# A change to a kernel

A Trainium2 kernel in raw Bass for eight cores. Each change is traced through the code before it is run; then its result is given, and at the end why.

## The inputs

From the reference program:

~~~python
kernel_name = 'mk_seq_postln_d1_jaxref_1024_dc3b3a'
def setup_inputs(seed: int = 0):
    np.random.seed(seed)
    _w = jnp.asarray
    def _L0_attn_setup():
        import jax, jax.numpy as jnp
        import numpy as np
        B, T, DIM, H = (2, 2048, 1024, 16)
        HD = DIM // H
        def _custom_softmax(a):
            a = jnp.clip(a, -100.0, 100.0)
            m = jnp.max(a, axis=-1, keepdims=True)
            e = jnp.exp(a - m)
            p = e / (jnp.sum(e, axis=-1, keepdims=True) + 1e-06)
            p = p + 1e-08
            return p / jnp.sum(p, axis=-1, keepdims=True)
        key = jax.random.key(seed)
        k1, k2, k3 = jax.random.split(key, 3)
        x = jax.random.normal(k1, (B, T, DIM), dtype=jnp.float32)
        w_qkv = jax.random.normal(k2, (3 * DIM, DIM), dtype=jnp.float32) / np.sqrt(DIM)
        w_proj = jax.random.normal(k3, (DIM, DIM), dtype=jnp.float32) / np.sqrt(DIM)
        return {'x': x, 'w_qkv': w_qkv, 'w_proj': w_proj}
    _L0_attn_in = _L0_attn_setup()
    def _L0_ffn_setup():
        import jax, jax.numpy as jnp
        import numpy as np
        D_MODEL, D_FF, RANK = (1024, 4096, 256)
        B, S = (4, 4096)
        key = jax.random.key(seed)
        ks = jax.random.split(key, 7)
        return {'x': jax.random.normal(ks[0], (B, S, D_MODEL), dtype=jnp.float32), 'U1': jax.random.normal(ks[1], (D_MODEL, RANK), dtype=jnp.float32) * 0.02, 'V1': jax.random.normal(ks[2], (RANK, D_FF), dtype=jnp.float32) * 0.02, 'b1': jnp.zeros((D_FF,), dtype=jnp.float32), 'U2': jax.random.normal(ks[3], (D_FF, RANK), dtype=jnp.float32) * 0.02, 'V2': jax.random.normal(ks[4], (RANK, D_MODEL), dtype=jnp.float32) * 0.02, 'b2': jnp.zeros((D_MODEL,), dtype=jnp.float32)}
    _L0_ffn_in = _L0_ffn_setup()
    _d = {
        "L0_attn_x": _L0_attn_in["x"],
        "L0_attn_w_qkv": _L0_attn_in["w_qkv"],
        "L0_attn_w_proj": _L0_attn_in["w_proj"],
        "L0_ffn_U1": _L0_ffn_in["U1"],
        "L0_ffn_V1": _L0_ffn_in["V1"],
        "L0_ffn_b1": _L0_ffn_in["b1"],
        "L0_ffn_U2": _L0_ffn_in["U2"],
        "L0_ffn_V2": _L0_ffn_in["V2"],
        "L0_ffn_b2": _L0_ffn_in["b2"],
    }
    _x0 = _d["L0_attn_x"]
    _d["L0_attn_x"] = jax.random.normal(jax.random.fold_in(jax.random.key(seed), 1), (8, 2048, 1024), dtype=_x0.dtype)
    del _x0
    return _d
~~~

## The kernel

This version passes the check below. Parts that the changes do not touch are left out, as marked.

~~~python
from contextlib import ExitStack
import numpy as np
import concourse.bass as bass
import concourse.mybir as mybir
from concourse.bass_utils import run_bass_kernel_spmd
F32 = mybir.dt.float32
BF16 = mybir.dt.bfloat16
AF = mybir.ActivationFunctionType
ALU = mybir.AluOpType
AX = mybir.AxisListType
T = 2048
D = 1024
RK = 256
NCC = 8
NP = 8
NCH = 4
CH = 512
SC = 0.125
EPS = 1e-5
ACONST = 1.0 + 2048e-8
BCONST = 2048e-14
KAPPA = 1e-6 - BCONST / ACONST
MASKVAL = -1.0e30
NPT = 8
NNM = 3
RESHAPE = 180
FILLED = 750
EMPTIED = 350
BY_ACT = ("qk", "v", "cv", "st", "h", "tr")
BY_DVE = ("md", "mr", "ms", "mf", "nm", "vs", "pj", "u1", "q2", "v2")
HALVED = ("v", "cv", "pj", "u1", "q2")
ONE_BANK = ("qk", "nm", "vs", "h")
LAST = NCH - 1
def width(c, j):
    return CH - max(0, 128 * (j - 4 * c))
def score_steps():
    out = [("nm", 0, 0)]
    for c in range(NCH):
        for p in range(NP):
            for j in range(4 * c + 4):
                out.append(("st", p, c, j))
                if j == 4 * c + 1:
                    nxt = (p + 1, c) if p < NP - 1 else (0, c + 1)
                    if nxt[1] < NCH:
                        out.append(("nm",) + nxt)
    return out
def value_steps():
    out = []
    for c in range(NCH):
        for p in range(NP):
            out += [("av", p, c, j) for j in range(4 * c + 4)] + [("e1", p, c)]
    return out
def maximum_steps():
    out = []
    for c in range(NCH):
        for p in range(NP):
            out += [("mf", p, c, ii, kc) for ii in range(4) for kc in range(c)]
            out += [("md", p, c), ("mr", p, c), ("ms", p, c)]
    return out
def projection_steps():
    out = []
    for ps in (range(0, 4), range(4, 8)):
        for c in range(2):
            out += [("qk", p, c, w) for p in ps for w in range(2)]
    out += [("v", tt, hf) for tt in range(8) for hf in range(2)]
    for c in range(2, 4):
        out += [("qk", p, c, w) for p in range(NP) for w in range(2)]
        out += [("vs",)] * (c == 2)
        out += [("v", tt, hf) for tt in range(4 * c, 4 * c + 4) for hf in range(2)]
        out += [("cv", hf) for hf in range(2)] * (c == 2)
    return out
def tail_steps():
    out = []
    for c in range(NCH):
        out += [("pj", 4 * c + t, hf) for t in range(4) for hf in range(2)]
        out += [("tr", 4 * c + t) for t in range(4)]
        out += [("u1", c, rt) for rt in range(2)]
        if c < LAST:
            for g in range(4):
                out += [("h", c, 8 * g + f) for f in range(8)]
                out += [("q2", c, g, rt) for rt in range(2)]
        else:
            for ft in range(32 + 4):
                if ft < 32:
                    out.append(("h", c, ft))
                if ft >= 4:
                    out.append(("ql", c, ft - 4))
            out.append(("qe",))
        out += [("v2", 4 * c + t) for t in range(4)]
    return out
def shape(s):
    if s[0] in ("st", "mf", "mr", "ms"):
        return "rows"
    return "columns" if s[0] in ("av", "nm") else "whole"
def pe_cols(s):
    k = s[0]
    if k in ("qk", "v", "pj", "q2", "u1", "cv"):
        return 4096
    if k in ("st", "av"):
        return 2 * width(s[2], s[3])
    return {"h": 1024, "ql": 1024, "v2": 2048, "tr": 1100, "md": 1536 + RESHAPE, "vs": 4000,
            "nm": 1024, "mf": 512, "mr": 512, "ms": 256, "qe": 0}[k]
def drain_cols(s):
    k = s[0]
    if k == "st":
        return 2 * width(s[2], s[3]) * 1.98 + 400
    return {"qk": 1420, "v": 2440, "cv": 2440, "h": 1640, "md": 2900, "mr": 3260, "ms": 2230,
            "mf": 2900, "nm": 1570, "vs": 1000, "pj": 6930, "tr": 2840, "u1": 2900, "q2": 2900,
            "v2": 6930}[k]
AHEAD, CAP = 750, 750
IDLE = {"ACT": 0.25, "DVE": 0.4, None: 0.0}
WEIGHT = {"tail": 900, "value": 600, "score": 1200, "maximum": 800, "projection": 400}
def order():
    streams = [tail_steps(), value_steps(), score_steps(), maximum_steps(), projection_steps()]
    weight = [WEIGHT[k] for k in ("tail", "value", "score", "maximum", "projection")]
    at = [0] * len(streams)
    end = {}
    busy = {"PE": 0.0, "ACT": 0.0, "DVE": 0.0, "POOL": 0.0}
# ... lines 119 to 126 left out
    sts = [x for x in score_steps() if x[0] == "st"]
    nst = {s: n for n, s in enumerate(sts)}
    never = float("inf")
    def got(*names):
        return max(end.get(n, never) for n in names)
    def ready(s):
# ... lines 133 to 159 left out
                if n >= 0:
                    r = max(r, got(("e2", n % 8, n // 8)))
            return r
        if k == "pj":
            return max(got(("e2", 7, s[1] // 4)), got(("ld", 2)), got(("xc", s[1])) - 4096)
        if k == "tr":
            return got(("n1", s[1]), ("pj", s[1] // 4 * 4 + 3, 1))
        if k == "u1":
            return got(("tr", 4 * s[1] + 3))
        if k == "h":
            r = got(("u1", s[1], 1))
            if s[1] < LAST and s[2] >= 8:
                r = max(r, got(("q2", s[1], s[2] // 8 - 1, 1)))
            if s[1] == LAST and s[2] >= 8:
                r = max(r, got(("ql", s[1], s[2] - 8)))
            return r
        if k == "q2":
            return got(("h", s[1], 8 * s[2] + 7))
        if k == "ql":
            return got(("h", s[1], s[2]))
        if k == "qe":
            return got(("ql", LAST, 31))
        if k == "v2":
            return got(("q2", s[1] // 4, 3, 1)) if s[1] // 4 < LAST else got(("qe",))
        raise ValueError(k)
    def place(step, eng, since, cols):
        later.append((since, eng, cols, step))
    def follow(s):
        k = s[0]
        if k == "e1":
            place(("e2",) + s[1:], "DVE", end[s], 1800)
        elif k == "pj" and s[2] == 1:
            place(("l1", s[1]), "ACT", end[s], 1500)
        elif k == "v2":
            place(("l2", s[1]), "ACT", end[s], 1500)
        elif k == "l1":
            place(("n1", s[1]), "DVE", end[s], 1900)
        elif k == "n1":
            place(("nb", s[1]), "DVE", end[s], 1900)
        elif k == "l2":
            place(("n2", s[1]), "DVE", end[s], 1900)
        elif k == "n2" and s[1] < 12:
            place(("xc", s[1] + 4), "POOL", end[s] + 30000, 5600)
        elif k == "v" and s[1:] == (7, 1):
# ... lines 204 to 210 left out
    def flush(now):
        for entry in list(later):
            since, eng, cols, s = entry
            if since <= max(now, busy.get(eng, 0.0)):
                later.remove(entry)
                if eng == "SP":
                    end[s] = since + cols
                else:
                    busy[eng] = max(busy[eng], since) + cols
                    end[s] = busy[eng] + EMPTIED
                out.append(s)
                follow(s)
    for c in range(NCH):
        place(("xs", c), "DVE", arrive["x", c], 10000)
    gelu = False
    last = None
    while any(at[i] < len(x) for i, x in enumerate(streams)) or later:
# ... lines 228 to 262 left out
        _, i, s, eng, t, need = best
# ... lines 264 to 267 left out
        end[s] = busy["PE"]
        if need:
            banks[s[:-1] if s[0] in HALVED else s] = need
            for b in need:
                bank[b] = never
        if s[0] == "h":
            if s[1] < LAST and s[2] % 8 == 0 or s[2] == 0:
                busy["ACT"] += 3000
            gelu = s[1] < LAST and s[2] % 8 < 7 or s[1] == LAST and s[2] < 31
        if s[0] == "qe":
            busy["DVE"] = max(busy["DVE"], end[s] + FILLED) + 3000
            end[s] = busy["DVE"] + EMPTIED
        if eng and not (s[0] in HALVED and s[-1] == 0):
            busy[eng] = max(busy[eng], busy["PE"] + FILLED) + drain_cols(s)
            end[s] = busy[eng] + EMPTIED
            for b in banks[s[:-1] if s[0] in HALVED else s]:
                bank[b] = end[s]
            if s[0] == "st" and s[3] >= 4 * s[2]:
                busy["POOL"] = max(busy["POOL"], busy["ACT"] + EMPTIED) + 1000
                end[("sel",) + s[1:]] = busy["POOL"] + EMPTIED
        follow(s)
    return out, banks
def build_nc():
    nc = bass.Bass("TRN2", target_bir_lowering=False)
    i_xc = nc.dram_tensor("xc", [NCH * 128, NCC * CH], F32, kind="ExternalInput").ap()
    i_xr = nc.dram_tensor("xr", [T, D], F32, kind="ExternalInput").ap()
    i_wqk = nc.dram_tensor("wqk", [NP * 128, 2048], F32, kind="ExternalInput").ap()
    i_wv = nc.dram_tensor("wv", [2 * 128, 4096], F32, kind="ExternalInput").ap()
    i_wp = nc.dram_tensor("wp", [128, 8192], F32, kind="ExternalInput").ap()
    i_u1 = nc.dram_tensor("u1", [128, 2048], F32, kind="ExternalInput").ap()
    i_w12 = nc.dram_tensor("w12", [4 * 128, 4096], F32, kind="ExternalInput").ap()
    i_v2 = nc.dram_tensor("v2", [128, 2048], F32, kind="ExternalInput").ap()
    i_b1 = nc.dram_tensor("b1h", [128, 32], F32, kind="ExternalInput").ap()
    i_b2 = nc.dram_tensor("b2r", [1, D], F32, kind="ExternalInput").ap()
    o_out = nc.dram_tensor("out", [T, D], F32, kind="ExternalOutput").ap()
    w12_16 = nc.dram_tensor("w12_16", [4 * 128, 4096], BF16).ap()
    stack = ExitStack()
    def alloc(st, name, shape, dt):
        return st.enter_context(nc.sbuf_tensor(name, shape, dt))
    def sem(name):
        return stack.enter_context(nc.semaphore(name))
    q_all = alloc(stack, "q_all", [128, NP * T], BF16)
    k_all = alloc(stack, "k_all", [128, NP * T], BF16)
# ... lines 311 to 315 left out
    M_TL = alloc(stack, "M_TL", [128, 128], BF16)
# ... lines 317 to 326 left out
    b1_sb = alloc(stack, "b1_sb", [128, 32], F32)
    st6 = alloc(stack, "st6", [128, 48], F32)
    mv = alloc(stack, "mv", [128, 8], F32)
    rst = alloc(stack, "rst", [128, 4], F32)
    grpB = ExitStack()
    x_bf = alloc(grpB, "x_bf", [128, NCH * 4096], BF16)
    wqk_bf = alloc(grpB, "wqk_bf", [128, NP * 2048], BF16)
    wv_bf = alloc(grpB, "wv_bf", [128, 8192], BF16)
    grpB.close()
    grpD = ExitStack()
    wp16 = alloc(grpD, "wp16", [128, 8192], BF16)
    u1_bf = alloc(grpD, "u1_bf", [128, 2048], BF16)
    cvb = alloc(grpD, "cvb", [128, D], F32)
    w12 = [alloc(grpD, f"w12_{i}", [128, 4096], BF16) for i in range(2)]
    xr = [alloc(grpD, f"xr{i}", [128, D], F32) for i in range(4)]
    b2b = alloc(grpD, "b2b", [128, D], F32)
    P_bf = alloc(grpD, "P_bf", [128, 1024], BF16)
    Q_bf = alloc(grpD, "Q_bf", [128, 1024], BF16)
    H_bf = alloc(grpD, "H_bf", [128, 8 * CH], BF16)
    Q_f = alloc(grpD, "Q_f", [128, 1024], F32)
    v2_bf = alloc(grpD, "v2_bf", [128, 2048], BF16)
    PU = stack.enter_context(nc.psum_tensor("PU", [128, 3072], F32))
    AVP = stack.enter_context(nc.psum_tensor("AVP", [128, 1024], F32))
# ... lines 350 to 363 left out
    s_unit = sem("s_unit")
    s_ua = sem("s_ua")
    s_ud = sem("s_ud")
# ... lines 367 to 373 left out
    s_o = sem("s_o")
    s_xc = sem("s_xc")
    s_bn = sem("s_bn")
    s_mv = sem("s_mv")
    s_lv = sem("s_lv")
    s_rs = sem("s_rs")
    s_n1 = sem("s_n1")
    s_nb = sem("s_nb")
    s_ql = sem("s_ql")
    s_qe = sem("s_qe")
    s_th = sem("s_th")
    s_xb = sem("s_xb")
    s_n2 = sem("s_n2")
    steps, banks = order()
    unit = {}
    emptied = {}
    holder = [None] * 6
    before = {}
    n_of = {"ACT": 0, "DVE": 0}
    index = {k: {} for k in ("st", "av", "sel", "e1", "nm", "l", "ms", "mr", "ql")}
    for s in steps:
        eng = "ACT" if s[0] in BY_ACT else "DVE" if s[0] in BY_DVE else None
        name = s[:-1] if s[0] in HALVED else s
        if eng and not (s[0] in HALVED and s[-1] == 1):
# ... lines 398 to 403 left out
        if eng and not (s[0] in HALVED and s[-1] == 0):
# ... lines 405 to 417 left out
    for cs in ((0, 1), (2,)):
        used[cs] = max(n for x, n in unit.items()
                       if x[0] == "qk" and x[2] in cs or x[0] == "v" and x[1] // 4 in cs)
    last_qkv = max(n for x, n in unit.items() if x[0] in ("qk", "v", "vs"))
    def col(name, n=0):
        return 512 * banks[name][n]
    def both(name, w=512, a=0):
        lo = 512 * banks[name][0]
        return PU[:, lo:lo + 1024].rearrange("q (b w) -> q b w", b=2)[:, :, a:w]
    def q(p, a, b):
        return q_all[:, T * p + a:T * p + b]
    def k(p, a, b):
        return k_all[:, T * p + a:T * p + b]
    def pe(e):
        def free(name):
            for eng, count in before[name].items():
                e.wait_ge(s_ua if eng == "ACT" else s_ud, count)
        def scores(s, p, i, a, b, off):
            for h in range(2):
                r, lo = 64 * h, col(s, h) + off
                mm = e.matmul(PU[:, lo:lo + b - a], q(p, 128 * i, 128 * i + 128)[r:r + 64, :],
                              k(p, a, b)[r:r + 64, :], start=True, stop=True)
            return mm
        e.wait_ge(s_msk, 4)
        e.wait_ge(s_cst, 4)
        for s in steps:
# ... lines 444 to 624 left out
            elif kind == "q2":
# ... lines 626 to 635 left out
                                  stop=(fl == 7))
                if rt == 1:
                    mm.then_inc(s_unit, 1)
            elif kind == "ql":
                _, c, ft = s
                n, fl = 4 * c + ft // 8, ft % 8
                if ft == 0:
                    e.wait_ge(s_o, 8 * NCH)
                e.wait_ge(s_ua, emptied["h", c, ft])
                for rt in range(2):
                    o = 2048 + 256 * fl + 128 * rt
                    mm = e.matmul(AVP[:, 512 * rt:512 * rt + 512], w12[n % 2][:, o:o + 128],
                                  H_bf[:, 512 * fl:512 * fl + 512], start=(ft == 0),
                                  stop=(ft == 31), skip_group_check=True)
                mm.then_inc(s_ql, 1)
            elif kind == "v2":
                tt = s[1]
                free(s)
                e.wait_ge(s_v2w, 16)
                if tt // 4 < LAST:
                    e.wait_ge(s_ud, emptied["q2", tt // 4, 3])
                else:
                    e.wait_ge(s_qe, 1)
                for hf in range(2):
                    lo = col(s, hf)
                    for rt in range(2):
                        o = 512 * rt + 128 * (tt % 4)
                        mm = e.matmul(PU[:, lo:lo + 512], Q_bf[:, o:o + 128],
                                      v2_bf[:, 1024 * rt + 512 * hf:1024 * rt + 512 * hf + 512],
                                      start=(rt == 0), stop=(rt == 1))
                mm.then_inc(s_unit, 1)
    def dve(e):
        e.memset(c64[:, :], 1.0 / 64).then_inc(s_cst, 1)
        e.memset(ones64[:, :], 1.0).then_inc(s_cst, 1)
# ... lines 670 to 674 left out
        def partial(p):
            return mxs[p % 2][:, :].rearrange("q (h i n) -> q h i n", h=2, i=4)
        def stats(tt, total, count):
            t = tt % 4
            e.wait_ge(s_ud, count)
            for hf in range(2):
                e.bn_stats(st6[:, 12 * t + 6 * hf:12 * t + 6 * hf + 6],
                           xr[t][:, 512 * hf:512 * hf + 512]).then_inc(s_bn, 1)
            e.wait_ge(s_bn, 2 * total + 2)
            e.bn_aggr(mv[:, 2 * t:2 * t + 2], st6[:, 12 * t:12 * t + 12]).then_inc(s_mv, 1)
        n_stats = 0
        for s in steps:
# ... lines 687 to 741 left out
            elif kind == "e2":
# ... lines 743 to 747 left out
                e.scalar_tensor_tensor(q(p, 512 * c, 512 * c + 512), AVP[:, 0:512],
                                       kv8[:, p:p + 1], alpha[n % 2][:, :], ALU.add,
                                       ALU.mult).then_inc(s_o, 1)
            elif kind in ("pj", "v2") and s[-1] != 0 or kind == "v2":
                tt = s[1]
                t = tt % 4
                e.wait_ge(s_xc if kind == "pj" else s_xb, tt + 1)
                e.tensor_add(xr[t][:, :].rearrange("q (h w) -> q h w", h=2), both(name),
                             xr[t][:, :].rearrange("q (h w) -> q h w", h=2)).then_inc(s_ud, 1)
                stats(tt, n_stats, emptied[name])
                n_stats += 1
            elif kind == "n1":
                tt = s[1]
                t = tt % 4
                e.wait_ge(s_rs, index["l"]["l1", tt] + 1)
                if tt >= 4:
                    e.wait_ge(s_unit, unit["q2", tt // 4 - 1, 3])
                e.tensor_scalar(H_bf[:, 1024 * t:1024 * t + 1024], xr[t][:, :],
                                mv[:, 2 * t:2 * t + 1], rst[:, t:t + 1], ALU.subtract,
                                ALU.mult).then_inc(s_n1, 1)
            elif kind == "nb":
                tt = s[1]
                t = tt % 4
                e.tensor_scalar(xr[t][:, :], xr[t][:, :], mv[:, 2 * t:2 * t + 1], rst[:, t:t + 1],
                                ALU.subtract, ALU.mult).then_inc(s_nb, 1)
            elif kind == "n2":
                tt = s[1]
                t = tt % 4
                e.wait_ge(s_rs, index["l"]["l2", tt] + 1)
                e.tensor_scalar(xr[t][:, :], xr[t][:, :], mv[:, 2 * t:2 * t + 1], rst[:, t:t + 1],
                                ALU.subtract, ALU.mult).then_inc(s_n2, 1)
            elif kind == "u1" and s[2] == 1:
                e.tensor_copy(P_bf[:, :].rearrange("q (h w) -> q h w", h=2),
                              both(name)).then_inc(s_ud, 1)
            elif kind == "q2" and s[3] == 1:
                _, c, g = name
                acc = Q_f[:, :].rearrange("q (h w) -> q h w", h=2)
                if g == 0:
                    e.tensor_copy(acc, both(name)).then_inc(s_ud, 1)
                else:
                    e.wait_ge(s_ud, emptied["q2", c, g - 1])
                    e.tensor_add(acc if g < 3 else Q_bf[:, :].rearrange("q (h w) -> q h w", h=2),
                                 both(name), acc).then_inc(s_ud, 1)
            elif kind == "qe":
                e.wait_ge(s_ql, 32)
                e.tensor_copy(Q_bf[:, :], AVP[:, :]).then_inc(s_qe, 1)
    def act(e):
        e.wait_ge(s_cst, 4)
        for s in steps:
            kind = s[0]
            name = s[:-1] if kind in HALVED else s
            if kind in BY_ACT and not (kind in HALVED and s[-1] == 0):
                e.wait_ge(s_unit, unit[name])
            if kind == "qk":
                _, p, c, w = s
# ... lines 803 to 836 left out
            elif kind in ("l1", "l2"):
                t, n = s[1] % 4, index["l"][s]
                e.wait_ge(s_mv, n + 1)
                e.activation(rst[:, t:t + 1], mv[:, 2 * t + 1:2 * t + 2], AF.Ln,
                             bias=cst[:, 1:2]).then_inc(s_lv, 1)
                e.wait_ge(s_lv, n + 1)
                e.activation(rst[:, t:t + 1], rst[:, t:t + 1], AF.Exp,
                             scale=-0.5).then_inc(s_rs, 1)
            elif kind == "tr":
                tt = s[1]
                e.wait_ge(s_unit, unit["pj", tt // 4 * 4 + 3])
                for hf in range(2):
                    lo = col(s, hf)
                    mm = e.activation(
                        q_all[:, :].rearrange("q (a t) -> q a t", a=8)[
                            :, 4 * hf:4 * hf + 4, 128 * tt:128 * tt + 128],
                        PU[:, lo:lo + 512].rearrange("q (a t) -> q a t", a=4), AF.Copy)
                    mm.then_inc(s_ua if hf == 1 else s_th, 1)
            elif kind == "h":
                _, c, ft = s
                lo, fl = col(s), ft % 8
                if ft == 0 and c == 0:
                    e.wait_ge(s_b1, 16)
                if c == LAST and ft >= 8:
                    e.wait_ge(s_ql, ft - 7)
                elif fl == 0 and c + ft > 0:
                    e.wait_ge(s_unit, unit[("q2", c, ft // 8 - 1) if ft else ("q2", c - 1, 3)])
                e.activation(H_bf[:, 512 * fl:512 * fl + 512], PU[:, lo:lo + 512],
                             AF.Gelu_apprx_tanh, bias=b1_sb[:, ft:ft + 1]).then_inc(s_ua, 1)
    def pool(e):
        e.memset(I_bf[:, :], 0.0).then_inc(s_msk, 1)
        e.memset(M_TL[:, :], 0.0).then_inc(s_msk, 1)
        e.wait_ge(s_msk, 2)
        e.affine_select(out=I_bf[:, :], in_=I_bf[:, :], compare_op=ALU.not_equal, fill=1.0, base=0,
                        pattern=[[-1, 128]], channel_multiplier=1).then_inc(s_msk, 1)
        e.affine_select(out=M_TL[:, :], in_=M_TL[:, :], compare_op=ALU.is_ge, fill=MASKVAL, base=0,
                        pattern=[[-1, 128]], channel_multiplier=1).then_inc(s_msk, 1)
        def load_x(c):
            e.dma_start(out=x_bf[:, 4096 * c:4096 * c + 4096],
                        in_=i_xc[128 * c:128 * c + 128, :]).then_inc(s_x[c], 16)
        def load_w(p):
            e.dma_start(out=wqk_bf[:, 2048 * p:2048 * p + 2048],
                        in_=i_wqk[128 * p:128 * p + 128, :]).then_inc(s_w[p], 16)
        load_x(0)
        for p in range(4):
            load_w(p)
        load_x(1)
        for p in range(4, 8):
            load_w(p)
        for hf in range(2):
            e.dma_start(out=wv_bf[:, 4096 * hf:4096 * hf + 4096],
                        in_=i_wv[128 * hf:128 * hf + 128, :]).then_inc(s_wv[hf], 16)
        load_x(2)
        load_x(3)
        e.dma_start(out=w12_16[:, :], in_=i_w12[:, :]).then_inc(s_wd, 16)
        for s in steps:
            kind = s[0]
            if kind == "st" and s[3] >= 4 * s[2]:
                buf = pt[index["st"][s] % NPT][:, :].rearrange("q (h w) -> q h w", h=2)[:, :, 0:128]
                e.wait_ge(s_ua, emptied[s])
                e.affine_select(out=buf, in_=buf, compare_op=ALU.is_ge, fill=0.0, base=0,
                                pattern=[[0, 2], [1, 128]],
                                channel_multiplier=-1).then_inc(s_sel, 1)
            elif kind == "ld" and s[1] == 0:
                e.wait_ge(s_unit, used[0, 1])
                e.wait_ge(s_xs, 2)
                e.dma_start(out=wp16[:, :], in_=i_wp[:, :]).then_inc(s_wp, 16)
            elif kind == "ld" and s[1] == 1:
                e.wait_ge(s_unit, used[2,])
                e.wait_ge(s_xs, 3)
                e.dma_start(out=u1_bf[:, :], in_=i_u1[:, :]).then_inc(s_u1, 16)
            elif kind == "ld" and s[1] == 2:
                e.wait_ge(s_unit, last_qkv)
                e.dma_start(out=v2_bf[:, :], in_=i_v2[:, :]).then_inc(s_v2w, 16)
            elif kind == "xc":
                tt = s[1]
                t = tt % 4
                e.wait_ge(s_xr[t], 16 * (tt // 4 + 1))
                if tt == 0:
                    e.wait_ge(s_ua, emptied["cv",])
                e.tensor_tensor(xr[t][:, :], xr[t][:, :], cvb[:, :], ALU.add).then_inc(s_xc, 1)
            elif kind == "nb":
                tt = s[1]
                t = tt % 4
                if tt == 0:
                    e.wait_ge(s_b2, 16)
                e.wait_ge(s_nb, tt + 1)
                e.tensor_tensor(xr[t][:, :], xr[t][:, :], b2b[:, :], ALU.add).then_inc(s_xb, 1)
    def sp(e):
        def load_xr(tt):
            e.dma_start(out=xr[tt % 4][:, :],
                        in_=i_xr[128 * tt:128 * tt + 128, :]).then_inc(s_xr[tt % 4], 16)
        def load_w12(n):
            if n >= 2:
                c, g = (n - 2) // 4, (n - 2) % 4
                if c < LAST:
                    e.wait_ge(s_unit, unit["q2", c, g])
                else:
                    e.wait_ge(s_ql, 8 * g + 8)
            g = n % 4
            e.dma_start(out=w12[n % 2][:, :],
                        in_=w12_16[128 * g:128 * g + 128, :]).then_inc(s_w12[n % 2], 16)
        e.dma_start(out=b1_sb[:, :], in_=i_b1[:, :]).then_inc(s_b1, 16)
        e.wait_ge(s_unit, last_qkv)
        e.wait_ge(s_xs, NCH)
        for tt in range(4):
            load_xr(tt)
# ... lines 944 to 946 left out
        load_w12(1)
        for c in range(NCH):
            for g in range(4):
                if 4 * c + g + 2 < 16:
                    load_w12(4 * c + g + 2)
            for t in range(4):
                e.wait_ge(s_n2, 4 * c + t + 1)
                tt = 4 * c + t
                e.dma_start(out=o_out[128 * tt:128 * tt + 128, :],
                            in_=xr[t][:, :]).then_inc(s_out[t], 16)
            if c < NCH - 1:
                for t in range(4):
                    e.wait_ge(s_out[t], 16 * (c + 1))
                    load_xr(4 * c + 4 + t)
        for t in range(4):
            e.wait_ge(s_out[t], 16 * NCH)
    block = stack.enter_context(nc.Block())
    @block.tensor
    def _(eng):
        pe(eng)
    @block.vector
    def _(eng):
        dve(eng)
    @block.scalar
    def _(eng):
        act(eng)
    @block.gpsimd
    def _(eng):
        pool(eng)
    @block.sync
    def _(eng):
        sp(eng)
# ... lines 979 to 982 left out
_CACHE = {}
# ... lines 984 to 996 left out
    u1 = np.asarray(L0_ffn_U1, f).reshape(NCC, 128, RK).transpose(1, 0, 2).reshape(128, 2048)
    v1g = v1.reshape(2, 128, 4, 1024).transpose(2, 1, 0, 3).reshape(512, 2048)
    u2g = u2.reshape(4, 8, 128, RK).transpose(0, 2, 1, 3).reshape(512, 2048)
    v2 = np.asarray(L0_ffn_V2, f).reshape(2, 128, D).transpose(1, 0, 2).reshape(128, 2048)
# ... lines 1001 to 1015 left out
~~~

## The check

Each version is built for the chip and then run in the instruction-level simulator with its race detector on. The run must end, and the outputs must be finite and agree with the reference within bounds. A version can fail by a data race, a semaphore race, a deadlock, NaN or inf, wrong values, a read of memory that it has not written, or a refusal by the build. The simulator fills memory that was never written with NaN and refuses most reads of bytes that still belong to an earlier tile. The race detector takes semaphore waits and drains, with what follows from them, as order. Queue order serves between TensorE's matmuls and transposes, except in the row-tile case below; on another engine it does not order a compute instruction's write after an earlier compute instruction's read, whatever the distance. It also counts as data races, when nothing orders them, two engines on one PSUM bank and 32-partition quadrant, reads included; two matmuls from different row tiles of one tiling mode into one bank and quadrant; and two Pool instructions in which different Q7 cores both read or both write the same 16 partitions, the cores being counted from each operand's start partition. A wait on an engine's compute instruction covers its earlier compute instructions. Most reads of SBUF or PSUM bytes last written under another tensor's name are refused, padding included.

## Change 1, to the kernel above

~~~diff
--- before.py
+++ after.py
@@ -26,11 +26,12 @@
 RESHAPE = 180
 FILLED = 750
 EMPTIED = 350
-BY_ACT = ("qk", "v", "cv", "st", "h", "tr")
-BY_DVE = ("md", "mr", "ms", "mf", "nm", "vs", "pj", "u1", "q2", "v2")
+BY_ACT = ("qk", "v", "cv", "st", "h", "tr", "g")
+BY_DVE = ("md", "mr", "ms", "mf", "nm", "vs", "pj", "u1", "q2", "v2", "pk", "u3", "v3")
 HALVED = ("v", "cv", "pj", "u1", "q2")
-ONE_BANK = ("qk", "nm", "vs", "h")
+ONE_BANK = ("qk", "nm", "vs", "h", "pk", "u3", "g", "v3")
 LAST = NCH - 1
+ON_ACT = (4 * LAST + 1, 4 * LAST + 3)
 def width(c, j):
     return CH - max(0, 128 * (j - 4 * c))
 def score_steps():
@@ -71,22 +72,27 @@
     return out
 def tail_steps():
     out = []
-    for c in range(NCH):
+    for c in range(LAST):
         out += [("pj", 4 * c + t, hf) for t in range(4) for hf in range(2)]
         out += [("tr", 4 * c + t) for t in range(4)]
         out += [("u1", c, rt) for rt in range(2)]
-        if c < LAST:
-            for g in range(4):
-                out += [("h", c, 8 * g + f) for f in range(8)]
-                out += [("q2", c, g, rt) for rt in range(2)]
-        else:
-            for ft in range(32 + 4):
-                if ft < 32:
-                    out.append(("h", c, ft))
-                if ft >= 4:
-                    out.append(("ql", c, ft - 4))
-            out.append(("qe",))
+        for g in range(4):
+            out += [("h", c, 8 * g + f) for f in range(8)]
+            out += [("q2", c, g, rt) for rt in range(2)]
         out += [("v2", 4 * c + t) for t in range(4)]
+    a = 4 * LAST
+    out += [("pk", a + t, hf) for t in range(3) for hf in range(2)]
+    out += [("pk", a + 3, 0), ("tr", a), ("pk", a + 3, 1), ("tr", a + 1), ("u3", 0), ("tr", a + 2),
+            ("g", 0), ("g", 1), ("g", 2), ("g", 3), ("tr", a + 3), ("u3", 1)]
+    for n in range(64):
+        out.append(("ql", n))
+        if n + 4 < 64:
+            out.append(("g", n + 4))
+        if n % 32 == 31:
+            out.append(("qe", n // 32))
+        if n == 38:
+            out += [("v3", a + t, hf) for t in range(2) for hf in range(2)]
+    out += [("v3", a + 2 + t, hf) for t in range(2) for hf in range(2)]
     return out
 def shape(s):
     if s[0] in ("st", "mf", "mr", "ms"):
@@ -94,19 +100,19 @@
     return "columns" if s[0] in ("av", "nm") else "whole"
 def pe_cols(s):
     k = s[0]
-    if k in ("qk", "v", "pj", "q2", "u1", "cv"):
+    if k in ("qk", "v", "pj", "q2", "u1", "cv", "pk", "u3"):
         return 4096
     if k in ("st", "av"):
         return 2 * width(s[2], s[3])
-    return {"h": 1024, "ql": 1024, "v2": 2048, "tr": 1100, "md": 1536 + RESHAPE, "vs": 4000,
+    return {"h": 1024, "ql": 512, "g": 512, "v3": 1024, "v2": 2048, "tr": 1100, "md": 1536 + RESHAPE, "vs": 4000,
             "nm": 1024, "mf": 512, "mr": 512, "ms": 256, "qe": 0}[k]
 def drain_cols(s):
     k = s[0]
     if k == "st":
         return 2 * width(s[2], s[3]) * 1.98 + 400
     return {"qk": 1420, "v": 2440, "cv": 2440, "h": 1640, "md": 2900, "mr": 3260, "ms": 2230,
-            "mf": 2900, "nm": 1570, "vs": 1000, "pj": 6930, "tr": 2840, "u1": 2900, "q2": 2900,
-            "v2": 6930}[k]
+            "mf": 2900, "nm": 1570, "vs": 1000, "pj": 2900, "tr": 2840, "u1": 2900, "q2": 2900,
+            "v2": 2900, "pk": 1650, "v3": 1650, "u3": 1650, "g": 1120}[k]
 AHEAD, CAP = 750, 750
 IDLE = {"ACT": 0.25, "DVE": 0.4, None: 0.0}
 WEIGHT = {"tail": 900, "value": 600, "score": 1200, "maximum": 800, "projection": 400}
@@ -160,27 +166,31 @@
                 if n >= 0:
                     r = max(r, got(("e2", n % 8, n // 8)))
             return r
-        if k == "pj":
+        if k in ("pj", "pk"):
             return max(got(("e2", 7, s[1] // 4)), got(("ld", 2)), got(("xc", s[1])) - 4096)
         if k == "tr":
-            return got(("n1", s[1]), ("pj", s[1] // 4 * 4 + 3, 1))
+            return got(("n1", s[1]))
         if k == "u1":
             return got(("tr", 4 * s[1] + 3))
+        if k == "u3":
+            return got(("tr", 4 * LAST + 2 * s[1] + 1))
         if k == "h":
             r = got(("u1", s[1], 1))
-            if s[1] < LAST and s[2] >= 8:
+            if s[2] >= 8:
                 r = max(r, got(("q2", s[1], s[2] // 8 - 1, 1)))
-            if s[1] == LAST and s[2] >= 8:
-                r = max(r, got(("ql", s[1], s[2] - 8)))
             return r
+        if k == "g":
+            return max(got(("u3", s[1] // 32)), got(("ql", s[1] - 16)) if s[1] >= 16 else 0.0)
         if k == "q2":
             return got(("h", s[1], 8 * s[2] + 7))
         if k == "ql":
-            return got(("h", s[1], s[2]))
+            return got(("g", s[1]))
         if k == "qe":
-            return got(("ql", LAST, 31))
+            return got(("ql", 32 * s[1] + 31))
         if k == "v2":
-            return got(("q2", s[1] // 4, 3, 1)) if s[1] // 4 < LAST else got(("qe",))
+            return got(("q2", s[1] // 4, 3, 1))
+        if k == "v3":
+            return max(got(("qe", s[1] // 2 % 2)), got(("nb", s[1])) + 6200)
         raise ValueError(k)
     def place(step, eng, since, cols):
         later.append((since, eng, cols, step))
@@ -188,16 +198,21 @@
         k = s[0]
         if k == "e1":
             place(("e2",) + s[1:], "DVE", end[s], 1800)
-        elif k == "pj" and s[2] == 1:
-            place(("l1", s[1]), "ACT", end[s], 1500)
-        elif k == "v2":
-            place(("l2", s[1]), "ACT", end[s], 1500)
+        elif k in ("pj", "pk") and s[2] == 1:
+            place(("l1", s[1]), "ACT", end["stats", s[1]], 1500)
+        elif k == "v2" or k == "v3" and s[2] == 1 and s[1] % 4 >= 2:
+            place(("l2", s[1]), "ACT", end["stats", s[1]], 1500)
+        elif s == ("g", 63):
+            for t in range(2):
+                place(("l2", 4 * LAST + t), "ACT", end[s], 1500)
         elif k == "l1":
-            place(("n1", s[1]), "DVE", end[s], 1900)
+            eng = "DVE" if s[1] < 4 * LAST else "ACT"
+            place(("n1", s[1]), eng, end[s], 1900 if eng == "DVE" else 2900)
         elif k == "n1":
-            place(("nb", s[1]), "DVE", end[s], 1900)
+            late = 0 if s[1] < 4 * LAST else 16000 - 4000 * (s[1] % 4)
+            place(("nb", s[1]), "DVE", end[s] + late, 1900)
         elif k == "l2":
-            place(("n2", s[1]), "DVE", end[s], 1900)
+            place(("n2", s[1]), "ACT" if s[1] in ON_ACT else "DVE", end[s], 1900)
         elif k == "n2" and s[1] < 12:
             place(("xc", s[1] + 4), "POOL", end[s] + 30000, 5600)
         elif k == "v" and s[1:] == (7, 1):
@@ -270,18 +285,24 @@
             banks[s[:-1] if s[0] in HALVED else s] = need
             for b in need:
                 bank[b] = never
-        if s[0] == "h":
-            if s[1] < LAST and s[2] % 8 == 0 or s[2] == 0:
+        if s[0] in ("h", "g"):
+            if s[0] == "h" and s[2] % 8 == 0 or s == ("g", 0):
                 busy["ACT"] += 3000
-            gelu = s[1] < LAST and s[2] % 8 < 7 or s[1] == LAST and s[2] < 31
+            gelu = s[0] == "h" and s[2] % 8 < 7
         if s[0] == "qe":
-            busy["DVE"] = max(busy["DVE"], end[s] + FILLED) + 3000
+            busy["DVE"] = max(busy["DVE"], end[s] + FILLED) + 1650
             end[s] = busy["DVE"] + EMPTIED
         if eng and not (s[0] in HALVED and s[-1] == 0):
             busy[eng] = max(busy[eng], busy["PE"] + FILLED) + drain_cols(s)
             end[s] = busy[eng] + EMPTIED
             for b in banks[s[:-1] if s[0] in HALVED else s]:
                 bank[b] = end[s]
+            if s[0] in ("pj", "v2"):
+                busy["DVE"] += 4000
+                end["stats", s[1]] = busy["DVE"] + EMPTIED
+            if s[0] in ("pk", "v3"):
+                busy["DVE"] += 1700 + 900 * s[2]
+                end["stats", s[1]] = busy["DVE"] + EMPTIED
             if s[0] == "st" and s[3] >= 4 * s[2]:
                 busy["POOL"] = max(busy["POOL"], busy["ACT"] + EMPTIED) + 1000
                 end[("sel",) + s[1:]] = busy["POOL"] + EMPTIED
@@ -328,6 +349,8 @@
     st6 = alloc(stack, "st6", [128, 48], F32)
     mv = alloc(stack, "mv", [128, 8], F32)
     rst = alloc(stack, "rst", [128, 4], F32)
+    ngm = alloc(stack, "ngm", [128, 4], F32)
+    nmr = alloc(stack, "nmr", [128, 4], F32)
     grpB = ExitStack()
     x_bf = alloc(grpB, "x_bf", [128, NCH * 4096], BF16)
     wqk_bf = alloc(grpB, "wqk_bf", [128, NP * 2048], BF16)
@@ -381,6 +404,10 @@
     s_nb = sem("s_nb")
     s_ql = sem("s_ql")
     s_qe = sem("s_qe")
+    s_ng = sem("s_ng")
+    s_nr = sem("s_nr")
+    s_w3 = [sem(f"s_w3_{i}") for i in range(4)]
+    s_nl = [sem(f"s_nl{i}") for i in range(4)]
     s_th = sem("s_th")
     s_xb = sem("s_xb")
     s_n2 = sem("s_n2")
@@ -418,6 +445,7 @@
     for cs in ((0, 1), (2,)):
         used[cs] = max(n for x, n in unit.items()
                        if x[0] == "qk" and x[2] in cs or x[0] == "v" and x[1] // 4 in cs)
+    last_st = max(n for x, n in unit.items() if x[0] in ("st", "mf", "md", "mr", "ms"))
     last_qkv = max(n for x, n in unit.items() if x[0] in ("qk", "v", "vs"))
     def col(name, n=0):
         return 512 * banks[name][n]
@@ -636,26 +664,11 @@
                                   stop=(fl == 7))
                 if rt == 1:
                     mm.then_inc(s_unit, 1)
-            elif kind == "ql":
-                _, c, ft = s
-                n, fl = 4 * c + ft // 8, ft % 8
-                if ft == 0:
-                    e.wait_ge(s_o, 8 * NCH)
-                e.wait_ge(s_ua, emptied["h", c, ft])
-                for rt in range(2):
-                    o = 2048 + 256 * fl + 128 * rt
-                    mm = e.matmul(AVP[:, 512 * rt:512 * rt + 512], w12[n % 2][:, o:o + 128],
-                                  H_bf[:, 512 * fl:512 * fl + 512], start=(ft == 0),
-                                  stop=(ft == 31), skip_group_check=True)
-                mm.then_inc(s_ql, 1)
             elif kind == "v2":
                 tt = s[1]
                 free(s)
                 e.wait_ge(s_v2w, 16)
-                if tt // 4 < LAST:
-                    e.wait_ge(s_ud, emptied["q2", tt // 4, 3])
-                else:
-                    e.wait_ge(s_qe, 1)
+                e.wait_ge(s_ud, emptied["q2", tt // 4, 3])
                 for hf in range(2):
                     lo = col(s, hf)
                     for rt in range(2):
@@ -663,6 +676,66 @@
                         mm = e.matmul(PU[:, lo:lo + 512], Q_bf[:, o:o + 128],
                                       v2_bf[:, 1024 * rt + 512 * hf:1024 * rt + 512 * hf + 512],
                                       start=(rt == 0), stop=(rt == 1))
+                mm.then_inc(s_unit, 1)
+            elif kind == "pk":
+                _, tt, hf = s
+                lo = col(s)
+                free(s)
+                e.wait_ge(s_o, 8 * NCH)
+                for p in range(NP):
+                    o = 1024 * p + 512 * hf
+                    mm = e.matmul(PU[:, lo:lo + 512], q(p, 128 * tt, 128 * tt + 128),
+                                  wp16[:, o:o + 512], start=(p == 0), stop=(p == NP - 1))
+                mm.then_inc(s_unit, 1)
+            elif kind == "u3":
+                half, lo = s[1], col(s)
+                a = 512 * LAST + 256 * half
+                free(s)
+                e.wait_ge(s_ua, emptied["tr", 4 * LAST + 2 * half + 1])
+                for rt in range(2):
+                    for cc in range(NCC):
+                        o = 256 * cc + 128 * rt
+                        mm = e.matmul(PU[:, lo + 256 * rt:lo + 256 * rt + 256],
+                                      u1_bf[:, o:o + 128], q(cc, a, a + 256), start=(cc == 0),
+                                      stop=(cc == NCC - 1), skip_group_check=True)
+                mm.then_inc(s_unit, 1)
+            elif kind == "g":
+                half, ft = divmod(s[1], 32)
+                lo = col(s)
+                free(s)
+                if ft == 0:
+                    e.wait_ge(s_ud, emptied["u3", half])
+                if half == 0 and ft % 8 == 0:
+                    e.wait_ge(s_w3[ft // 8], 16)
+                for rt in range(2):
+                    o = 4096 * (ft // 8) + 1024 * rt + 128 * (ft % 8)
+                    mm = e.matmul(PU[:, lo:lo + 256], k_all[:, o:o + 128],
+                                  P_bf[:, 512 * rt + 256 * half:512 * rt + 256 * half + 256],
+                                  start=(rt == 0), stop=(rt == 1))
+                mm.then_inc(s_unit, 1)
+            elif kind == "ql":
+                n = s[1]
+                half, ft = divmod(n, 32)
+                if n == 0:
+                    e.wait_ge(s_o, 8 * NCH)
+                e.wait_ge(s_ua, emptied["g", n])
+                for rt in range(2):
+                    o = 4096 * (ft // 8) + 2048 + 256 * (ft % 8) + 128 * rt
+                    lo = 512 * half + 256 * rt
+                    mm = e.matmul(AVP[:, lo:lo + 256], k_all[:, o:o + 128],
+                                  H_bf[:, 256 * (n % 16):256 * (n % 16) + 256],
+                                  start=(ft + rt == 0), stop=(ft == 31), skip_group_check=True)
+                mm.then_inc(s_ql, 1)
+            elif kind == "v3":
+                _, tt, hf = s
+                lo = col(s)
+                free(s)
+                e.wait_ge(s_qe, tt // 2 % 2 + 1)
+                for rt in range(2):
+                    o = 512 * rt + 128 * (tt % 4)
+                    mm = e.matmul(PU[:, lo:lo + 512], Q_bf[:, o:o + 128],
+                                  v2_bf[:, 1024 * rt + 512 * hf:1024 * rt + 512 * hf + 512],
+                                  start=(rt == 0), stop=(rt == 1))
                 mm.then_inc(s_unit, 1)
     def dve(e):
         e.memset(c64[:, :], 1.0 / 64).then_inc(s_cst, 1)
@@ -748,6 +821,27 @@
                 e.scalar_tensor_tensor(q(p, 512 * c, 512 * c + 512), AVP[:, 0:512],
                                        kv8[:, p:p + 1], alpha[n % 2][:, :], ALU.add,
                                        ALU.mult).then_inc(s_o, 1)
+            elif kind in ("pk", "v3"):
+                _, tt, hf = s
+                t, lo = tt % 4, col(s)
+                row = xr[t][:, 512 * hf:512 * hf + 512]
+                if hf == 0:
+                    e.wait_ge(s_xc if kind == "pk" else s_xb, tt + 1)
+                e.tensor_add(row, PU[:, lo:lo + 512], row).then_inc(s_ud, 1)
+                e.wait_ge(s_ud, emptied[s])
+                e.bn_stats(st6[:, 12 * t + 6 * hf:12 * t + 6 * hf + 6], row).then_inc(s_bn, 1)
+                if hf == 1:
+                    e.wait_ge(s_bn, 2 * n_stats + 2)
+                    e.bn_aggr(mv[:, 2 * t:2 * t + 2], st6[:, 12 * t:12 * t + 12]).then_inc(s_mv, 1)
+                    n_stats += 1
+                    e.wait_ge(s_mv, n_stats)
+                    e.tensor_scalar(ngm[:, t:t + 1], mv[:, 2 * t:2 * t + 1], -1.0, None,
+                                    ALU.mult).then_inc(s_ng, 1)
+            elif kind == "u3":
+                lo, a = col(s), 256 * s[1]
+                e.tensor_copy(P_bf[:, :].rearrange("q (h w) -> q h w", h=2)[:, :, a:a + 256],
+                              PU[:, lo:lo + 512].rearrange("q (h w) -> q h w",
+                                                           h=2)).then_inc(s_ud, 1)
             elif kind in ("pj", "v2") and s[-1] != 0 or kind == "v2":
                 tt = s[1]
                 t = tt % 4
@@ -756,7 +850,7 @@
                              xr[t][:, :].rearrange("q (h w) -> q h w", h=2)).then_inc(s_ud, 1)
                 stats(tt, n_stats, emptied[name])
                 n_stats += 1
-            elif kind == "n1":
+            elif kind == "n1" and s[1] < 4 * LAST:
                 tt = s[1]
                 t = tt % 4
                 e.wait_ge(s_rs, index["l"]["l1", tt] + 1)
@@ -770,12 +864,13 @@
                 t = tt % 4
                 e.tensor_scalar(xr[t][:, :], xr[t][:, :], mv[:, 2 * t:2 * t + 1], rst[:, t:t + 1],
                                 ALU.subtract, ALU.mult).then_inc(s_nb, 1)
-            elif kind == "n2":
+            elif kind == "n2" and s[1] not in ON_ACT:
                 tt = s[1]
                 t = tt % 4
                 e.wait_ge(s_rs, index["l"]["l2", tt] + 1)
                 e.tensor_scalar(xr[t][:, :], xr[t][:, :], mv[:, 2 * t:2 * t + 1], rst[:, t:t + 1],
-                                ALU.subtract, ALU.mult).then_inc(s_n2, 1)
+                                ALU.subtract, ALU.mult).then_inc(
+                                    s_n2 if tt < 4 * LAST else s_nl[t], 1)
             elif kind == "u1" and s[2] == 1:
                 e.tensor_copy(P_bf[:, :].rearrange("q (h w) -> q h w", h=2),
                               both(name)).then_inc(s_ud, 1)
@@ -789,10 +884,15 @@
                     e.tensor_add(acc if g < 3 else Q_bf[:, :].rearrange("q (h w) -> q h w", h=2),
                                  both(name), acc).then_inc(s_ud, 1)
             elif kind == "qe":
-                e.wait_ge(s_ql, 32)
-                e.tensor_copy(Q_bf[:, :], AVP[:, :]).then_inc(s_qe, 1)
+                half = s[1]
+                e.wait_ge(s_ql, 32 * half + 32)
+                e.tensor_copy(
+                    Q_bf[:, :].rearrange("q (h w) -> q h w", h=2)[:, :, 256 * half:256 * half + 256],
+                    AVP[:, 512 * half:512 * half + 512].rearrange("q (h w) -> q h w",
+                                                                  h=2)).then_inc(s_qe, 1)
     def act(e):
         e.wait_ge(s_cst, 4)
+        n_nr = 0
         for s in steps:
             kind = s[0]
             name = s[:-1] if kind in HALVED else s
@@ -844,7 +944,6 @@
                              scale=-0.5).then_inc(s_rs, 1)
             elif kind == "tr":
                 tt = s[1]
-                e.wait_ge(s_unit, unit["pj", tt // 4 * 4 + 3])
                 for hf in range(2):
                     lo = col(s, hf)
                     mm = e.activation(
@@ -857,12 +956,35 @@
                 lo, fl = col(s), ft % 8
                 if ft == 0 and c == 0:
                     e.wait_ge(s_b1, 16)
-                if c == LAST and ft >= 8:
-                    e.wait_ge(s_ql, ft - 7)
-                elif fl == 0 and c + ft > 0:
+                if fl == 0 and c + ft > 0:
                     e.wait_ge(s_unit, unit[("q2", c, ft // 8 - 1) if ft else ("q2", c - 1, 3)])
                 e.activation(H_bf[:, 512 * fl:512 * fl + 512], PU[:, lo:lo + 512],
                              AF.Gelu_apprx_tanh, bias=b1_sb[:, ft:ft + 1]).then_inc(s_ua, 1)
+            elif kind == "g":
+                n, lo = s[1], col(s)
+                ft, o = n % 32, 256 * (n % 16)
+                if n == 8:
+                    e.wait_ge(s_unit, unit["tr", 4 * LAST + 3])
+                if n >= 16:
+                    e.wait_ge(s_ql, n - 15)
+                e.activation(H_bf[:, o:o + 256], PU[:, lo:lo + 256], AF.Gelu_apprx_tanh,
+                             bias=b1_sb[:, ft:ft + 1]).then_inc(s_ua, 1)
+            elif kind == "n1" and s[1] >= 4 * LAST or kind == "n2" and s[1] in ON_ACT:
+                tt = s[1]
+                t, n = tt % 4, index["l"]["l" + kind[1], tt]
+                e.wait_ge(s_rs, n + 1)
+                e.wait_ge(s_ng, tt % 4 + 1 + 4 * (kind == "n2"))
+                e.activation(nmr[:, t:t + 1], ngm[:, t:t + 1], AF.Copy,
+                             scale=rst[:, t:t + 1]).then_inc(s_nr, 1)
+                n_nr += 1
+                e.wait_ge(s_nr, n_nr)
+                if kind == "n1":
+                    e.wait_ge(s_unit, unit["q2", LAST - 1, 3])
+                    e.activation(H_bf[:, 1024 * t:1024 * t + 1024], xr[t][:, :], AF.Identity,
+                                 scale=rst[:, t:t + 1], bias=nmr[:, t:t + 1]).then_inc(s_n1, 1)
+                else:
+                    e.activation(xr[t][:, :], xr[t][:, :], AF.Identity, scale=rst[:, t:t + 1],
+                                 bias=nmr[:, t:t + 1]).then_inc(s_nl[t], 1)
     def pool(e):
         e.memset(I_bf[:, :], 0.0).then_inc(s_msk, 1)
         e.memset(M_TL[:, :], 0.0).then_inc(s_msk, 1)
@@ -928,11 +1050,7 @@
                         in_=i_xr[128 * tt:128 * tt + 128, :]).then_inc(s_xr[tt % 4], 16)
         def load_w12(n):
             if n >= 2:
-                c, g = (n - 2) // 4, (n - 2) % 4
-                if c < LAST:
-                    e.wait_ge(s_unit, unit["q2", c, g])
-                else:
-                    e.wait_ge(s_ql, 8 * g + 8)
+                e.wait_ge(s_unit, unit["q2", (n - 2) // 4, (n - 2) % 4])
             g = n % 4
             e.dma_start(out=w12[n % 2][:, :],
                         in_=w12_16[128 * g:128 * g + 128, :]).then_inc(s_w12[n % 2], 16)
@@ -947,11 +1065,19 @@
         load_w12(1)
         for c in range(NCH):
             for g in range(4):
-                if 4 * c + g + 2 < 16:
+                if 4 * c + g + 2 < 4 * LAST:
                     load_w12(4 * c + g + 2)
+            if c == LAST:
+                e.wait_ge(s_unit, last_st)
+                for g in range(4):
+                    e.dma_start(out=k_all[:, 4096 * g:4096 * g + 4096],
+                                in_=w12_16[128 * g:128 * g + 128, :]).then_inc(s_w3[g], 16)
             for t in range(4):
-                e.wait_ge(s_n2, 4 * c + t + 1)
                 tt = 4 * c + t
+                if c < LAST:
+                    e.wait_ge(s_n2, tt + 1)
+                else:
+                    e.wait_ge(s_nl[t], 1)
                 e.dma_start(out=o_out[128 * tt:128 * tt + 128, :],
                             in_=xr[t][:, :]).then_inc(s_out[t], 16)
             if c < NCH - 1:
~~~

### Trace

1. Hunks in order.
 - Step lists: adds kinds `pk`, `u3`, `g`, `v3`, and `ON_ACT` = (13, 15). `tail_steps` runs the old form for c=0..2 and a new last chunk.
 - Cost tables, `ready`, `follow`: costs and orders; `n1` of 12..15 and `n2` of 13, 15 go to ACT; `nb` is delayed.
 - Memory: `ngm`, `nmr` [128,4] F32; semaphores `s_ng`, `s_nr`, `s_w3` (4), `s_nl` (4); `last_st`.
 - pe: the old `ql` goes; `pk`, `u3`, `g`, `ql`, `v3` are added on PU, AVP, k_all, H_bf, P_bf, Q_bf.
 - dve: `pk`/`v3`, `u3`, and `qe` by halves; limits on `n1` and `n2`.
 - act: loses one wait in `tr`; gains `g`, `n1`, `n2`.
 - sp: w12 ring ends at n=11; k_all is reloaded with weights; last outputs wait `s_nl[t]`.

2. k_all as weight store. SP does `e.wait_ge(s_unit, last_st)`, then four DMAs of 4096 columns, 16384 = NP*T in all. Could a matmul still read keys? `last_st` is the largest unit of `st`, `mf`, `md`, `mr`, `ms`. Matmuls complete in program order, so that count covers earlier PE reads too, each `nm` included, since the last `st` follows the last `nm` in its stream. PE reads the new bytes after `s_w3[ft // 8] >= 16` at ft=0, 8, 16, 24 of half 0. Half 1 and `ql` follow on the same queue. The name stays k_all. Each DMA has its own semaphore, as the Trainium skill's DMA page advises for transfers in flight together. This closes.

3. Weight indices. For ft=0: o=0 and 1024 (V1 halves), U2 at 2048 + 128*rt. For ft=31: 12288+1024*rt+896, and U2 at 12288+2048+1792+128*rt, which ends at 16384. These match the `w12` layout.

4. H_bf. `n1` writes 1024*t after `s_unit >= unit["q2", 2, 3]`, so chunk 2 reads are over. `g` writes 256*(n%16): n=0..7 overwrite the t=0,1 areas. Are `tr` 12 and 13 over? PE `g(0)` comes after both in the queue and ACT waits for its unit. n=8..15 overwrite t=2,3; at n==8 ACT waits `unit["tr", 15]`. n=16 waits `s_ql >= 1`, n=63 waits 48, which means ql(47), the reader of slot 15. All are covered. `ql(n)` waits `emptied["g", n]`.

5. AVP. Half 0 takes bank 0 (0..511), half 1 bank 1 (512..1023). `start=(ft + rt == 0)`: the first matmul clears the whole bank's bits, so rt=1 at ft=0 overwrites its 256 columns and then accumulates. The PSUM page of the Trainium skill gives this as a working idiom on disjoint columns. `qe(0)` waits 32 and reads bank 0 while PE writes bank 1; `qe(1)` waits 64. PE's `s_o >= 32` covers all `e2` reads of AVP. In `u3`, rt=1 has its own start and clears bits after rt=0 is complete; data stays.

6. P_bf and Q_bf. `u3(half)` writes columns 256*half in both rt blocks. u3(1) runs beside `g` of half 0, which reads the other columns. `h` of chunk 2 precedes `u3` on PE. `qe(0)` writes Q_bf 0..255 and 512..767, after chunk 2's `v2` matmuls through `s_ql`. `v3` of 12, 13 reads those; `v3` of 14, 15 waits `s_qe >= 2`. Disjoint from qe(1)'s writes.

7. The wait removed from `tr`. `tr(tt)` writes q_all columns 128*tt in eight blocks, and the projection of the same tt reads exactly those. With `tr` 12 ahead of `pk(15, 1)`, does any other tile's read overlap? `pk(15)` reads columns 1920..2047, `tr` 12 writes 1536..1663. pk(12) precedes tr(12) on PE. Chunk 0..2 lists keep all `pj` ahead of `tr`. Closed.

8. DVE statistics. For `pk(12,0)`: `s_xc >= 13`, add, wait `emptied[s]`, `bn_stats`; at hf=1 `s_bn >= 2*12+2 = 26`, `bn_aggr`, `s_mv >= 13`, `ngm`. st6 rewritten by `v3(12,0)` was read by an aggregate already waited on. mv is rewritten after `s_xb`, which follows the `nb` that read it. For `ngm`, `v3` follows `qe(0)`, whose chain passes `g(8)` and `tr` 15, thus ACT's `n1`. n_stats ends at 32.

9. ACT `n1`/`n2`. `s_ng` waits are 1..4 for `n1`; 13 needs 6 and 15 needs 8 for `n2`. DVE produces pk 12..15, then v3 12..15, in that order. `s_nr` is waited before nmr is used as bias. rst: `l2` rewrites it after `s_mv`, hence after DVE's `nb`, and ACT's own earlier `n1` reads are covered by g(8)'s wait. `l2` order: 12, 13 after g(63), then 14, 15; this equals the aggregate order, so `s_mv >= n + 1` means the right tile. s_n1 now gets increments from DVE (12) and ACT (4), but ACT's first waits for chunk 2's last `q2`, which follows `tr` 11, so the two sets are ordered. Final outputs use separate `s_nl[t]`.

10. `nb` on DVE writes xr[t] and reads rst[t]. The printed branch has no wait, and `n1` of 12..15 now reads xr on ACT. Is the pair ordered? u3(0)'s copy covers n1 12, 13; `nb(15)`, set 4000 after its `n1`, may precede u3(1)'s copy. The printed old code has a related need: `n1` read xr and `nb` wrote it on DVE, and for tile 15 the schedule puts nothing with a wait between them (`u1` needs `tr` 15 first). Queue order does not cover that write after read under the check, and the old version passes. A wait ahead of the branches, in the omitted opening of the dve loop, would account for it; `s_n1` would serve either engine. Those lines are left out, so this stays the open point.

11. Order of `nb`. Delays of 16000, 12000, 8000, 4000 could reverse the order only if `n1` ends lie under 4000 apart; two `pk` halves cost 8192 per tile. Insertion order in `later` also keeps 12..15. `s_nb`, `s_xb` counts hold.

12. Legality. `g` and `u3` outputs fit one bank; Pool touches no PSUM; scale and bias are [128,1] operands. u1, wp16 and v2_bf were waited on by PE in earlier chunks. The `w12` ring loads 12 groups for three chunks.

13. Weighing: all buffers, counts and banks close on printed lines save step 10. The riskiest new access is SP's overwrite of k_all, closed by `e.wait_ge(s_unit, last_st)`. The forecast is a pass, with a data race at `nb` as the alternative.

Verdict before the run: it passes the check (chance of passing: 70 in 100).

### Result

The version failed with a data race.

~~~text
RaceCondition: Single-core race (core 0)
READ(rst) without proper synchronization with prior op WRITE(rst) which is Activation instruction #639, but this READ is only synchronized with Activation instructions through #637.
Prior Instruction I-11097 : ACT Activation out=[dt.float32@rst_set+1:[[4, 128], [1, 1]]] in=[dt.float32@rst_set+1:[[4, 128], [1, 1]], 0, -0.5, 0] func=ActivationFunctionType.Exp  update:S[s_rs]++1
Current Instruction I-9405 : DVE TensorScalarPtr out=[dt.float32@xr1_set:[[1024, 128], [1, 1024]]] in=[dt.float32@xr1_set:[[1024, 128], [1, 1024]], dt.float32@mv_set+2:[[8, 128], [1, 1]], dt.float32@rst_set+1:[[4, 128], [1, 1]]] op0=AluOpType.subtract reverse0=False op1=AluOpType.mult reverse1=False apply_transpose=False is_tensor_scalar_addr=False is_scalar_tensor_tensor=False is_tensor_tensor_scan=False negate_second_output=False  update:S[s_nb]++1
~~~

## Trying a fix

Step 10 points at the printed `nb` branch, but asks only about `xr`; the message is about `rst`. ACT #639 is the `Exp` that writes `rst` column 1. DVE's `nb` reads it and is ordered only after ACT #637. The write with `s_rs` and tile slot 1 fit tile 13. Before the change, DVE's own `n1` waited on `s_rs` ahead of `nb`. The limit `s[1] < 4 * LAST` moved that wait to ACT for tiles 12 to 15, and `nb` got none. A repair has to order `nb` after the `Exp` and after ACT's `n1`, which reads the same `xr[t]` that `nb` overwrites. A wait on `s_rs` gives only the first; `s_n1` at `tt + 1` gives both. The printed `n2` branches keep their `s_rs` waits.

~~~diff
--- before.py
+++ after.py
@@ -863,4 +863,5 @@
                 tt = s[1]
                 t = tt % 4
+                e.wait_ge(s_n1, tt + 1)
                 e.tensor_scalar(xr[t][:, :], xr[t][:, :], mv[:, 2 * t:2 * t + 1], rst[:, t:t + 1],
                                 ALU.subtract, ALU.mult).then_inc(s_nb, 1)
~~~

`n1` adds one to `s_n1` per tile, 12 on DVE and then 4 on ACT, so `tt + 1` names the right tile. ACT's first increment follows PE's `q2` of chunk 2, hence DVE's twelve. `follow` places `nb` only after its `n1`, so the wait points back in the step list and should close no cycle. What remains is a second fault in the new last chunk that the first report hid. Chance of passing: 83 in 100.

The patched version passed the check.

The pass confirms that the wait closes the reported race and that no second fault appears in this check; the patched version was not run on a chip. The order that `nb` lacked is now real. For tiles 0 to 11, which passed without it, `s_n1` adds more order than this check asked for. The forecast's "hence DVE's twelve" likely rests on the left-out `tr` wait in `pe`. DVE gives up running `nb` ahead of its `n1`; no part of the change is lost.

## Why change 1 failed

A wait orders the later instructions of the engine that executes it. It orders another engine's instructions only where that engine in turn waits on an increment that comes after it. `nb` had inherited its order from the wait that DVE ran for `n1`. The Trainium skill's overview calls unsynchronized access to one memory a real hazard. On a chip `nb` could take tile 9's old scale, or overwrite `xr` under ACT's read; the modelled delay only makes that less likely.

The trace in hindsight. Step 10 reached the right branch, noted "The printed branch has no wait", then looked only at `xr`. It never asked who writes `rst` on ACT before `nb` reads it. Listing the waits that left DVE would have exposed the gap.

It also claimed "u3(0)'s copy covers n1 12, 13". That needs the copy to stand ahead of `nb` on DVE, which `late = 16000 - 4000 * (s[1] % 4)` does not promise. The copy's unit follows PE's wait on `emptied["tr", 13]`, which likely follows `n1` 13 through left-out lines, so the message suggests that the copy had not come first.

It then supposed a wait ahead of the branches; the message rules out one that covers this `Exp`. What, if anything, orders the older `n1` and `nb` pair on `xr` is not printed. Step 9 checked that the rewrite of `rst` by `l2` comes after its readers, but not that `nb` reads after the `Exp` of `l1`.

Step 8's counts for tile 12 are also wrong, though without harm. Twelve `pj` and twelve `v2` tiles come first, so `n_stats` is 24 there and the waits are `s_bn >= 50` and `s_mv >= 25`, not 26 and 13. Step 11 says that insertion order in `later` keeps tiles 12 to 15 in order, but `flush` passes over an entry whose `since` has not been reached, so a later entry with a smaller `since` can go first. The spacing of the `n1` ends also decides that order. The patched version also orders the `xr` pair that step 10 left open.

To carry over. When an instruction moves to another engine, list the waits that leave with it and check each later instruction on the old engine for every operand, scalar operands included, that those waits had covered.
